# A change to a kernel

A Trainium2 kernel in Tile. Each change is traced through the code before it is run; then its result is given, and at the end why.

## The inputs

From the reference program:

~~~python
kernel_name = 'mk_gnn_preln_d4_gnn_r16_eb39a3'
~~~

The reference program's inputs, by name, type and shape:

~~~text
x: float32 [3125, 64]
src: int32 [100000]
dst: int32 [100000]
edge_attr_32: float32 [100000, 32]
edge_attr_64: float32 [100000, 64]
edge_attr_9: float32 [100000, 9]
edge_type_65: int32 [100000]
L0_gnn_Wq0: float32 [64, 64]
L0_gnn_bq0: float32 [64]
L0_gnn_Wk0: float32 [64, 64]
L0_gnn_bk0: float32 [64]
L0_gnn_Wv0: float32 [64, 64]
L0_gnn_bv0: float32 [64]
L0_gnn_We0: float32 [32, 64]
L0_gnn_Ws0: float32 [64, 64]
L0_gnn_bs0: float32 [64]
L0_gnn_Wq1: float32 [64, 64]
L0_gnn_bq1: float32 [64]
L0_gnn_Wk1: float32 [64, 64]
L0_gnn_bk1: float32 [64]
L0_gnn_Wv1: float32 [64, 64]
L0_gnn_bv1: float32 [64]
L0_gnn_We1: float32 [32, 64]
L0_gnn_Ws1: float32 [64, 64]
L0_gnn_bs1: float32 [64]
L0_gnn_Wq2: float32 [64, 64]
L0_gnn_bq2: float32 [64]
L0_gnn_Wk2: float32 [64, 64]
L0_gnn_bk2: float32 [64]
L0_gnn_Wv2: float32 [64, 64]
L0_gnn_bv2: float32 [64]
L0_gnn_We2: float32 [32, 64]
L0_gnn_Ws2: float32 [64, 64]
L0_gnn_bs2: float32 [64]
L0_gnn_prelu_a: float32 []
L1_gnn_Wq: float32 [64, 128]
L1_gnn_Cqk: float32 [64, 9, 128]
L1_gnn_Cv: float32 [64, 9, 128]
L1_gnn_k_w1: float32 [64, 64]
L1_gnn_k_b1: float32 [64]
L1_gnn_k_w2: float32 [64, 128]
L1_gnn_k_b2: float32 [128]
L1_gnn_v_w1: float32 [64, 64]
L1_gnn_v_b1: float32 [64]
L1_gnn_v_w2: float32 [64, 128]
L1_gnn_v_b2: float32 [128]
L1_gnn_W_out: float32 [128, 64]
L1_gnn_W_self: float32 [64, 64]
L1_gnn_gamma: float32 [64]
L1_gnn_beta: float32 [64]
L2_gnn_w1_l: float32 [64, 64]
L2_gnn_b1: float32 [64]
L2_gnn_w1_r: float32 [64, 64]
L2_gnn_w2_l: float32 [64, 64]
L2_gnn_b2: float32 [64]
L2_gnn_w2_r: float32 [64, 64]
L3_gnn_W: float32 [2, 65, 64, 64]
L3_gnn_root: float32 [2, 64, 64]
L3_gnn_bias: float32 [2, 64]
L3_gnn_res_W: float32 [2, 64, 64]
L3_gnn_res_b: float32 [2, 64]
~~~

## The kernel

This version passes the check below. Parts that the changes do not touch are left out, as marked.

~~~python
import math
from contextlib import ExitStack
import concourse.bass as bass
import concourse.tile as tile
from concourse import mybir
from concourse._compat import with_exitstack
F32 = mybir.dt.float32
BF16 = mybir.dt.bfloat16
I32 = mybir.dt.int32
AF = mybir.ActivationFunctionType
ALU = mybir.AluOpType
AX = mybir.AxisListType
PSUM = bass.MemoryType.PSUM
DRAM = bass.MemoryType.DRAM
P = 128
N = 3125
NP = 125
NT = 25
D = 64
E = 100000
NS = 784
EP = P * NS
G = 16
NG = NS // G
GE = P * G
LASTP = (E - (NG - 1) * GE) // G
LO = 64
HI = 49
QROWS = LO * HI
DE, DS, DF = 32, 9, 64
C32, C64, C9, CK = 0, 32, 96, 105
ROW = 108
OV = 128
R = 65
BIG = 1.0e30
@with_exitstack
def gnn_stack(ctx: ExitStack, tc: tile.TileContext, a: dict, out: bass.AP):
    nc = tc.nc
    V, S, PE, GP = nc.vector, nc.scalar, nc.tensor, nc.gpsimd
    const = ctx.enter_context(tc.tile_pool(name="const", bufs=1))
    node = ctx.enter_context(tc.tile_pool(name="node", bufs=1))
    wts = ctx.enter_context(tc.tile_pool(name="wts", bufs=2))
    dram = ctx.enter_context(tc.tile_pool(name="dram", bufs=1, space=DRAM))
    dcum = ctx.enter_context(tc.tile_pool(name="dcum", bufs=2, space=DRAM))
    def dma(dst, src):
        return nc.sync.dma_start(dst, src)
    def gather(dst, table, idx):
        return GP.indirect_dma_start(
            out=dst, out_offset=None, in_=table,
            in_offset=bass.IndirectOffsetOnAxis(ap=idx, axis=0),
        )
    def bcast_rows(ap, parts):
        n = ap.shape[-1]
        return bass.AP(tensor=ap.tensor, offset=ap.offset, ap=[[0, parts], [1, n]])
    def slots(table, g):
        return table.rearrange("(p j) f -> p j f", p=P)[:, g * G:(g + 1) * G, :]
    diff = const.tile([P, P], I32, name="diff")
    GP.iota(diff, pattern=[[1, P]], base=0, channel_multiplier=-1)
    ident = const.tile([P, P], F32, name="ident")
    V.tensor_scalar(ident, diff, 0.0, None, op0=ALU.is_equal)
    before = const.tile([P, P], F32, name="before")
    V.tensor_scalar(before, diff, 0.0, None, op0=ALU.is_gt)
    after = const.tile([P, P], F32, name="after")
    V.tensor_scalar(after, diff, 0.0, None, op0=ALU.is_lt)
    identb = const.tile([P, P], BF16, name="identb")
    V.tensor_copy(identb, ident)
    ones = const.tile([P, P], F32, name="ones")
    V.memset(ones, 1.0)
    srci = const.tile([P, NS], I32, name="srci")
    dsti = const.tile([P, NS], I32, name="dsti")
    msgi = const.tile([P, NS], I32, name="msgi")
    wrel = const.tile([P, NS], F32, name="wrel")
    typf = const.tile([P, NS], F32, name="typf")
    same = const.tile([P, NS], F32, name="same")
    reset = const.tile([P, NG, 2, G + 1], F32, name="reset")
    prevm = const.tile([P, P], F32, name="prevm")
    prevt = const.tile([P, P], F32, name="prevt")
    prevneg = const.tile([P, P], F32, name="prevneg")
    begi = const.tile([NP, NT], I32, name="begi")
    endi = const.tile([NP, NT], I32, name="endi")
    cari = const.tile([NP, NT], I32, name="cari")
    rcnt = const.tile([NP, NT], F32, name="rcnt")
    tab = dram.tile([EP, ROW], F32, name="tab")
    qx = dram.tile([EP + N, D], F32, name="qx")
    qxf = dram.tile([EP + N, OV], F32, name="qxf")
    offt = dram.tile([HI, LO], F32, name="offt")
    cntt = dram.tile([HI, LO], F32, name="cntt")
    wt = dram.tile([EP, 2 * OV], F32, name="wt")
    sht = dram.tile([NS, 3 * DS, P], BF16, name="sht")
    with tc.tile_pool(name="skey", bufs=1) as kp, tc.tile_pool(name="swork", bufs=2) as wp, tc.tile_pool(
        name="srow", bufs=3
    ) as rp, tc.tile_pool(name="sps", bufs=1, space=PSUM) as pp:
        zeros = kp.tile([P, G, D], F32, name="zeros")
        V.memset(zeros, 0.0)
        onesr = kp.tile([P, LO], F32, name="onesr")
        V.memset(onesr, 1.0)
        iot = kp.tile([P, LO], I32, name="iot")
        GP.iota(iot, pattern=[[1, LO]], base=0, channel_multiplier=0)
        iof = kp.tile([P, LO], F32, name="iof")
        V.tensor_copy(iof, iot)
        keys = {}
        for name, pad in (("dst", N), ("src", 0), ("edge_type_65", 0)):
            t = kp.tile([P, NG, G], I32, name=f"k_{name}")
            V.memset(t[:, NG - 1, :], pad)
            flat = a[name]
            full = flat[0:(NG - 1) * GE].rearrange("(g p j) -> p g j", p=P, j=G)
            for g0 in range(0, NG - 1, 16):
                dma(t[:, g0:g0 + 16, :], full[:, g0:g0 + 16, :])
# ... lines 109 to 111 left out
        dsf = kp.tile([P, NG, G], F32, name="dsf")
        digi = kp.tile([P, NG, G], I32, name="digi")
        lo = kp.tile([P, NG, G], F32, name="lo")
        hi = kp.tile([P, NG, G], F32, name="hi")
# ... lines 116 to 122 left out
        def one_hots(g):
            oh = wp.tile([P, G, HI + LO], BF16, name="oh", tag="oh", bufs=3)
            V.tensor_tensor(oh[:, :, :HI], iof[:, :HI].unsqueeze(1).to_broadcast([P, G, HI]),
                            hi[:, g, :].unsqueeze(2).to_broadcast([P, G, HI]), op=ALU.is_equal)
            V.tensor_tensor(oh[:, :, HI:], iof.unsqueeze(1).to_broadcast([P, G, LO]),
                            lo[:, g, :].unsqueeze(2).to_broadcast([P, G, LO]), op=ALU.is_equal)
            return oh
        ph = pp.tile([HI, LO], F32, name="ph", tag="ph")
# ... lines 131 to 135 left out
        hist = kp.tile([HI, LO], F32, name="hist")
        V.tensor_copy(hist, ph)
        hinc = kp.tile([HI, LO], F32, name="hinc")
        V.tensor_tensor_scan(hinc, onesr[:HI, :], hist, 0.0, op0=ALU.mult, op1=ALU.add)
        po = pp.tile([HI, 2], F32, name="po", tag="ph")
        PE.matmul(po[:, 0:1], lhsT=before[:HI, :HI], rhs=hinc[:, LO - 1:LO], start=True, stop=True)
        hoff = kp.tile([HI, 1], F32, name="hoff")
        V.tensor_copy(hoff, po[:, 0:1])
        hexc = kp.tile([HI, LO], F32, name="hexc")
        V.tensor_sub(hexc, hinc, hist)
        V.tensor_scalar(hexc, hexc, hoff, None, op0=ALU.add)
        dma(offt, hexc)
        dma(cntt, hist)
        posi = kp.tile([P, NG, G], I32, name="posi")
        base = hexc
        for g in range(NG):
            last = g == NG - 1
            np_, ne = (LASTP, LASTP * G) if last else (P, GE)
            rows = rp.tile([P, G, ROW], F32, name="rows", tag="rows")
            dall = wp.tile([P, GE], I32, name="dall", tag="dall")
# ... lines 156 to 169 left out
            pc = pp.tile([HI, G, LO], F32, name="pc", tag="pc")
# ... lines 171 to 177 left out
            free = wp.tile([HI, G, LO], F32, name="free", tag="free")
            V.tensor_tensor(free, pc, base.unsqueeze(1).to_broadcast([HI, G, LO]), op=ALU.add)
            pt = pp.tile([HI, G, P], BF16, name="pt", tag="pt")
            for j in range(G):
                PE.transpose(pt[:, j, :], oh[:, j, :HI], identb)
            oht = wp.tile([HI, G, P], F32, name="oht", tag="oht")
            for b in range(2):
                S.copy(oht[:, b * 8:b * 8 + 8, :], pt[:, b * 8:b * 8 + 8, :])
            pb = pp.tile([P, G, LO], F32, name="pb", tag="pb")
            for j in range(G):
                PE.matmul(pb[:, j, :], lhsT=oht[:, j, :], rhs=free[:, j - 1, :] if j else base, start=True, stop=True)
            sel = wp.tile([P, G, LO], F32, name="sel", tag="sel")
            V.tensor_tensor(sel, pb, oh[:, :, HI:], op=ALU.mult)
            pos = wp.tile([P, G], F32, name="pos", tag="pos")
            V.tensor_reduce(pos, sel, axis=AX.X, op=ALU.add)
            rank = wp.tile([P, G], F32, name="rank", tag="rank")
            dpj = dall.rearrange("q (p j) -> q p j", j=G)
            for j in range(G):
                t = wp.tile([P, P], F32, name="tie", tag="tie")
# ... lines 197 to 207 left out
    with tc.tile_pool(name="fkey", bufs=1) as kp, tc.tile_pool(name="fwork", bufs=2) as wp, tc.tile_pool(
        name="fps", bufs=1, space=PSUM
    ) as pp:
        key = kp.tile([P, NS, 3], F32, name="key")
        dma(key, tab.rearrange("(p j) f -> p j f", p=P)[:, :, CK:CK + 3])
        srcf, dstf = (kp.tile([P, NS], F32, name=n) for n in ("srcf", "dstf"))
# ... lines 214 to 217 left out
        V.scalar_tensor_tensor(msgi, srcf, float(R), typf, op0=ALU.mult, op1=ALU.add)
# ... lines 219 to 225 left out
        ps = pp.tile([P, 2, P], F32, name="pfl", tag="pfl")
        PE.matmul(ps[:, 0, :], lhsT=first.to_broadcast([P, P]), rhs=ident, start=True, stop=True)
        PE.matmul(ps[:, 1, :], lhsT=last.to_broadcast([P, P]), rhs=ident, start=True, stop=True)
        fl = kp.tile([P, 2, P], F32, name="fl")
# ... lines 230 to 233 left out
        off = kp.tile([NP, NT], F32, name="off")
        num = kp.tile([NP, NT], F32, name="num")
        for t, src in ((off, offt), (num, cntt)):
            dma(t, src.rearrange("h l -> (h l)")[0:N].rearrange("(p t) -> p t", t=NT))
        V.tensor_scalar(rcnt, num, 1.0, None, op0=ALU.max)
        V.reciprocal(rcnt, rcnt)
        has, endf, quo, rem, tmp = (kp.tile([NP, NT], F32, name=n) for n in ("has", "endf", "quo", "rem", "ntmp"))
        qi = kp.tile([NP, NT], I32, name="qi")
        GP.iota(qi, pattern=[[1, NT]], base=EP, channel_multiplier=NT)
        V.tensor_copy(quo, qi)
        V.tensor_scalar(has, num, 0.0, None, op0=ALU.is_gt)
# ... lines 245 to 251 left out
        V.tensor_scalar(endf, endf, float(EP), None, op0=ALU.add)
# ... lines 253 to 257 left out
        V.tensor_scalar(tmp, rem, 0.0, None, op0=ALU.is_lt)
        V.tensor_sub(quo, quo, tmp)
        V.tensor_scalar(tmp, rem, float(NS), None, op0=ALU.is_ge)
        V.tensor_add(quo, quo, tmp)
        V.tensor_scalar(tmp, quo, float(NS), None, op0=ALU.mult)
        V.tensor_tensor(tmp, off, tmp, op=ALU.is_lt)
        V.scalar_tensor_tensor(quo, quo, float(-P), tmp, op0=ALU.add, op1=ALU.mult)
        V.tensor_scalar(quo, quo, float(P), None, op0=ALU.add)
        V.tensor_copy(cari, quo)
    x = node.tile([NP, NT, D], F32, name="x")
    h = node.tile([NP, NT, D], F32, name="h")
    eps = node.tile([NP, 1], F32, name="eps")
    V.memset(eps, 1e-5)
    def nodes(ap):
        return ap.rearrange("(p t) d -> p t d", t=NT)
    def store_nodes(dst, src):
        for p0, p1 in ((0, 112), (112, NP)):
            dma(dst[p0:p1], src[p0:p1])
    def layernorm_relu():
        with tc.tile_pool(name="ln", bufs=1) as lp:
            st = lp.tile([NP, 3, NT], F32, name="lnst")
            cen = lp.tile([NP, NT, D], F32, name="lncen")
            sq = lp.tile([NP, NT, D], F32, name="lnsq")
            V.tensor_reduce(st[:, 0, :], x, axis=AX.X, op=ALU.add)
            V.tensor_scalar(st[:, 0, :], st[:, 0, :], 1.0 / D, None, op0=ALU.mult)
            V.tensor_sub(cen, x, st[:, 0, :].unsqueeze(2).to_broadcast([NP, NT, D]))
            S.activation(sq, cen, AF.Square)
            V.tensor_reduce(st[:, 1, :], sq, axis=AX.X, op=ALU.add)
            S.activation(st[:, 2, :], st[:, 1, :], AF.Sqrt, bias=eps, scale=1.0 / D)
            V.reciprocal(st[:, 2, :], st[:, 2, :])
            V.tensor_mul(cen, cen, st[:, 2, :].unsqueeze(2).to_broadcast([NP, NT, D]))
            V.tensor_scalar(h, cen, 0.0, None, op0=ALU.max)
    def transposed(pool, pp, src, w, name, rows=None, bufs=None):
        t = pool.tile([rows or w, NT, NP], F32, name=name)
        if rows:
            V.memset(t[w:rows], 1.0)
        for t0 in range(0, NT, 4):
            n = min(4, NT - t0)
            ps = pp.tile([P, 4, P], F32, name="ptr", tag="ptr", bufs=bufs)
            for i in range(n):
                PE.transpose(ps[:w, i, :NP], src[:, t0 + i, :], ident[:NP, :NP])
            S.copy(t[:w, t0:t0 + n, :], ps[:w, :n, :NP])
        return t
    def spread_queries(pool, qx, qt, qq, group):
        w = qq.shape[-1]
        zq = pool.tile([QROWS - N, w], F32, name="zq")
# ... lines 304 to 313 left out
    def load_queries(qg, qx, qt, g):
        if g:
            dma(qg, slots(qx[0:EP, :], g)[:, :, :])
        else:
            gather(qg[:, 0, :], qt[:], dsti[:, 0:1])
            dma(qg[:, 1:, :], slots(qx[0:EP, :], g)[:, 1:, :])
    def run_on(t, j, s):
        V.scalar_tensor_tensor(t[:, j], t[:, j - 1], same[:, s:s + 1], t[:, j], op0=ALU.mult, op1=ALU.add)
    def fill_queries(qg, prev, g, j0=0, j1=G):
        if j0 == 0 and prev is not None:
            V.scalar_tensor_tensor(qg[:, 0], prev[:, G - 1], same[:, g * G:g * G + 1], qg[:, 0],
                                   op0=ALU.mult, op1=ALU.add)
        for j in range(max(j0, 1), j1):
            run_on(qg, j, g * G + j)
        return qg
    def zero_row(cum, car, zr):
        dma(cum[EP:EP + 1, :], zr)
        dma(car[P:P + 1, :], zr)
    def end_rows(pool, cum, car, w):
        e = pool.tile([NP, NT, w], F32, name="erow")
        c = pool.tile([NP, NT, w], F32, name="crow")
        for t in range(NT):
            gather(e[:, t, :], cum[:], endi[:, t:t + 1])
            gather(c[:, t, :], car[:], cari[:, t:t + 1])
        return e, c
    def edge_softmax(H, VW, groups, name):
        W = VW + 2
        SW = VW + 1
        cum = dcum.tile([EP + 1, H * W], F32, name=f"cum_{name}", tag="cum")
        car = dram.tile([P + 1, H * W], F32, name=f"car_{name}")
        tail = wts.tile([P, H, W], F32, name="tail", tag="tail")
        with tc.tile_pool(name="sm", bufs=3) as sp:
            zr = sp.tile([1, H, W], F32, name="zr", bufs=1)
# ... lines 347 to 350 left out
            def weigh(g, alpha, fill):
# ... lines 352 to 356 left out
                rs = sp.tile([P, 2, H, G + 1], F32, name="rs")
                S.copy(rs, reset[:, g].unsqueeze(2).to_broadcast([P, 2, H, G + 1]))
                m1, mt = (sp.tile([P, H, G + 1], F32, name=n) for n in ("m1", "mt"))
# ... lines 360 to 362 left out
                ew = sp.tile([P, H, G + 1], F32, name="ew")
# ... lines 364 to 366 left out
                data = sp.tile([P, G + 1, H, W], F32, name="data", bufs=2 if H > 2 else 3)
# ... lines 368 to 386 left out
    def carries(car, tail, H, VW):
        W, SW = VW + 2, VW + 1
        with tc.tile_pool(name="cr", bufs=2) as cp, tc.tile_pool(name="crp", bufs=1, space=PSUM) as pp:
            cr = cp.tile([P, H, W], F32, name="cr", bufs=1)
            for i in range(H):
                pm = pp.tile([P, P], F32, name="pm")
                PE.matmul(pm, lhsT=tail[:, i, SW:W].to_broadcast([P, P]), rhs=ident, start=True, stop=True)
                am = cp.tile([P, P], F32, name="am")
# ... lines 395 to 399 left out
                pt = pp.tile([P, P], F32, name="pt")
                PE.transpose(pt, am, ident)
                at = cp.tile([P, P], F32, name="at")
                V.tensor_copy(at, pt)
                pv = pp.tile([P, SW], F32, name="pv")
# ... lines 405 to 407 left out
    def merged(pool, cum, car, H, VW):
        W, SW = VW + 2, VW + 1
# ... lines 410 to 412 left out
        mm = pool.tile([NP, 2, NT, H], F32, name="mm")
        mx = pool.tile([NP, NT, H], F32, name="mx")
        V.tensor_tensor(mx, e[:, :, :, SW], c[:, :, :, SW], op=ALU.max)
        V.tensor_sub(mm[:, 0], e[:, :, :, SW], mx)
        V.tensor_sub(mm[:, 1], c[:, :, :, SW], mx)
        S.activation(mm, mm, AF.Exp)
        for i, t in enumerate((e, c)):
            for k in range(H):
                V.tensor_mul(t[:, :, k, :SW], t[:, :, k, :SW],
                             mm[:, i, :, k:k + 1].to_broadcast([NP, NT, SW]))
        V.tensor_add(e[:, :, :, :SW], e[:, :, :, :SW], c[:, :, :, :SW])
        V.tensor_scalar(mx, e[:, :, :, VW], 1e-16, None, op0=ALU.add)
        V.reciprocal(mx, mx)
        o = pool.tile([NP, NT, H, VW], F32, name="osm")
        for k in range(H):
            V.tensor_mul(o[:, :, k, :], e[:, :, k, :VW], mx[:, :, k:k + 1].to_broadcast([NP, NT, VW]))
        return o
    def edge_sum(pool, table, idx, name, weight=None, beside=iter(())):
        cum = dcum.tile([EP + 1, D], F32, name=f"cum_{name}", tag="cum")
        car = dram.tile([P + 1, D], F32, name=f"car_{name}")
        with tc.tile_pool(name="es", bufs=3) as sp, tc.tile_pool(name="esp", bufs=1, space=PSUM) as pp:
            zr = sp.tile([1, D], F32, name="zr", bufs=1)
            V.memset(zr, 0.0)
            zero_row(cum, car, zr)
            prev = None
            for g in range(NG):
                next(beside, None)
                m = sp.tile([P, G, D], F32, name="msg", bufs=4)
                for j in range(G):
                    gather(m[:, j, :], table, idx[:, g * G + j:g * G + j + 1])
                if weight is not None:
                    V.tensor_mul(m, m, weight[:, g * G:(g + 1) * G].unsqueeze(2).to_broadcast([P, G, D]))
                for j in range(G):
                    if prev is not None:
                        V.scalar_tensor_tensor(m[:, j, :], prev, same[:, g * G + j:g * G + j + 1], m[:, j, :],
                                               op0=ALU.mult, op1=ALU.add)
                    prev = m[:, j, :]
                dma(slots(cum[0:EP, :], g), m)
            pv = pp.tile([P, D], F32, name="pv")
            PE.matmul(pv, lhsT=prevm, rhs=prev, start=True, stop=True)
            cr = sp.tile([P, D], F32, name="cr", bufs=1)
            V.tensor_copy(cr, pv)
            dma(car[0:P, :], cr)
        e, c = end_rows(pool, cum, car, D)
        V.tensor_add(e, e, c)
        return e
    dma(x, nodes(a["x"]))
    layernorm_relu()
    slope = node.tile([NP, 1], F32, name="slope")
    dma(slope, bcast_rows(a["L0_gnn_prelu_a"], NP))
    def edge_weights(cp, ep, pp):
        w1 = cp.tile([P, P], F32, name="w1")
        b1 = cp.tile([P, 1], F32, name="b1")
        w2 = cp.tile([P, OV], F32, name="w2")
        b2 = cp.tile([3, 2, OV], F32, name="b2")
# ... lines 468 to 473 left out
        parts = [cp.tile([3, 2, OV], BF16, name=f"b2p{k}") for k in range(3)]
        acc = cp.tile([3, 2, OV], F32, name="b2acc")
# ... lines 476 to 482 left out
        b2r = cp.tile([3, 2, OV], BF16, name="b2r")
        V.tensor_copy(b2r, acc)
        one3 = cp.tile([3, P], BF16, name="one3")
        V.memset(one3, 1.0)
        zeros = cp.tile([P, 8, OV], F32, name="zeros")
        V.memset(zeros, 0.0)
        rows = sht.rearrange("t k p -> (t k) p")
        for s0 in range(0, NS, 8):
            ef = ep.tile([P, 8, DF + DS], F32, name="ef")
            dma(ef, tab.rearrange("(p j) f -> p j f", p=P)[:, s0:s0 + 8, C64:C64 + DF + DS])
            pe = pp.tile([P, 4, P], F32, name="pe", tag="pe", bufs=2)
            for i in range(4):
                e2 = ep.tile([P, 2, DF], F32, name="e2")
# ... lines 496 to 499 left out
            eT = ep.tile([P, 4, P], F32, name="eT")
            S.copy(eT, pe)
            hid = ep.tile([P, 2, 4, P], F32, name="hid")
            for k in range(2):
                ph = pp.tile([P, 4, P], F32, name="ph", tag="pe", bufs=2)
# ... lines 505 to 508 left out
            s3 = ep.tile([P, 8, 3, DS], BF16, name="s3")
            rest = ep.tile([P, 2, 8, DS], F32, name="srest")
# ... lines 511 to 515 left out
            pst = pp.tile([4 * 3 * DS, 2, P], BF16, name="pst", tag="pe", bufs=2)
            for q in range(2):
                PE.transpose(pst[:, q, :], s3[:, 4 * q:4 * q + 4].rearrange("p j k s -> p (j k s)"), identb)
            sT = ep.tile([4 * 3 * DS, 2, P], BF16, name="sT")
            S.copy(sT, pst)
            for q in range(2):
                t0 = (s0 + 4 * q) * 3 * DS
                dma(rows[t0:t0 + 4 * 3 * DS, :], sT[:, q, :])
            wo = ep.tile([P, 8, 2 * OV], F32, name="wo")
            for i0 in (0, 2):
                pw = [pp.tile([P, 2, 2, OV], F32, name=f"pw{m}") for m in range(2)]
                for m in range(2):
                    PE.matmul(pw[m], lhsT=one3, rhs=b2r[:, m, :].unsqueeze(1).to_broadcast([3, 4, OV]),
                              start=True, stop=False)
                for i in range(2):
                    for k in range(2):
                        for m in range(2):
                            r = slice(m * D, (m + 1) * D)
                            PE.matmul(pw[m][:, i, k, :], lhsT=hid[r, k, i0 + i, :], rhs=w2[r, :], start=False,
                                      stop=(i == 1 and k == 1))
                for m in range(2):
                    S.copy(wo[:, 2 * i0:2 * i0 + 4, m * OV:(m + 1) * OV], pw[m].rearrange("p i k o -> p (i k) o"))
            dma(wt.rearrange("(p j) f -> p j f", p=P)[:, s0:s0 + 8, :], wo)
            dma(qxf[0:EP, :].rearrange("(p j) f -> p j f", p=P)[:, s0:s0 + 8, :], zeros)
            yield
    def transformer(l, H, C, weights):
        w = {k: a[f"L0_gnn_{k}{l}"] for k in ("Wq", "bq", "Wk", "bk", "Wv", "bv", "We", "Ws", "bs")}
        kvt = dram.tile([N, 2 * D], F32, name=f"kvt{l}")
        qt = dram.tile([QROWS, D], F32, name=f"qt{l}")
        skip = wts.tile([NP, NT, D], F32, name="skip", tag="skip")
        we = wts.tile([P, 4, D], F32, name="we", tag="we")
# ... lines 547 to 549 left out
        with tc.tile_pool(name="tn", bufs=1) as tp, tc.tile_pool(name="tnp", bufs=2, space=PSUM) as pp:
            wa = tp.tile([D + 1, 4 * D], F32, name="wa")
            for i, nm in enumerate("kvqs"):
                dma(wa[:D, i * D:(i + 1) * D], w[f"W{nm}"])
                dma(wa[D:D + 1, i * D:(i + 1) * D], w[f"b{nm}"].rearrange("(o d) -> o d", o=1))
            hT = transposed(tp, pp, h, D, "hT", D + 1, bufs=1)
            kv = tp.tile([NP, NT, 2 * D], F32, name="kv")
            qq = tp.tile([NP, NT, D], F32, name="qq")
            for t in range(NT):
                ps = pp.tile([NP, 4 * D], F32, name="pn", tag="pn")
                PE.matmul(ps, lhsT=hT[:, t, :], rhs=wa, start=True, stop=True)
                V.tensor_copy(kv[:, t, :], ps[:, :2 * D])
                S.mul(qq[:, t, :], ps[:, 2 * D:3 * D], 1.0 / math.sqrt(C))
                V.tensor_copy(skip[:, t, :], ps[:, 3 * D:])
            store_nodes(nodes(kvt[:]), kv)
            spread_queries(tp, qx, qt, qq, f"q{l}")
        with tc.tile_pool(name="te", bufs=3) as ep, tc.tile_pool(name="tep", bufs=1, space=PSUM) as pp:
            prevq = [None]
            def group(g):
                for _ in range(1 if g % 3 else 2):
                    next(weights, None)
                kvg = ep.tile([P, G, 2 * D], F32, name="kvg")
                qg = ep.tile([P, G, D], F32, name="qg")
                ea = ep.tile([P, G, DE], F32, name="ea")
                dma(ea, slots(tab, g)[:, :, C32:C32 + DE])
                load_queries(qg, qx, qt, g)
                for j in range(G):
                    s = g * G + j
                    gather(kvg[:, j, :], kvt[:], srci[:, s:s + 1])
                pt = pp.tile([P, 4, P], F32, name="pt")
                for i in range(4):
                    PE.transpose(pt[:, i, :], ea[:, 4 * i:4 * i + 4, :].rearrange("p a f -> p (a f)"), ident)
                eaT = ep.tile([P, 4, P], F32, name="eaT", bufs=2)
                S.copy(eaT, pt)
                prevq[0] = fill_queries(qg, prevq[0], g)
                for b in range(2):
                    pe = pp.tile([P, 2, 4, D], F32, name="pe", bufs=2)
                    for i in range(2):
                        PE.matmul(pe[:, i], lhsT=eaT[:, 2 * b + i, :], rhs=we, start=True, stop=True)
                    kve = kvg[:, 8 * b:8 * b + 8, :].rearrange("p j (k d) -> p j k d", k=2)
                    V.tensor_add(kve, kve, pe.rearrange("p i j d -> p (i j) d").unsqueeze(2).to_broadcast([P, 8, 2, D]))
                prod = ep.tile([P, G, H, C], F32, name="prod", bufs=2)
                V.tensor_mul(prod.rearrange("p g h c -> p g (h c)"), qg, kvg[:, :, :D])
                alpha = ep.tile([P, H, G + 1], F32, name="alpha", bufs=2)
                V.tensor_reduce(alpha[:, :, 1:].rearrange("p h g -> p g h"), prod, axis=AX.X, op=ALU.add)
                def fill(data, wgt):
                    V.tensor_mul(data[:, :, :, :C], kvg[:, :, D:].rearrange("p g (h c) -> p g h c", h=H),
                                 wgt.unsqueeze(3).to_broadcast([P, G, H, C]))
                return alpha, fill
            def groups(weigh):
                for g in range(NG):
                    for _ in weigh(g, *group(g)):
                        pass
            cum, car, tail = edge_softmax(H, C, groups, f"t{l}")
        carries(car, tail, H, C)
        with tc.tile_pool(name="tf", bufs=1) as fp:
            o = merged(fp, cum, car, H, C)
            V.tensor_add(h, skip, o.rearrange("p t h c -> p t (h c)"))
            if l < 2:
                neg = fp.tile([NP, NT, D], F32, name="neg")
                V.tensor_scalar(neg, h, 0.0, slope, op0=ALU.min, op1=ALU.mult)
                V.scalar_tensor_tensor(h, h, 0.0, neg, op0=ALU.max, op1=ALU.add)
            else:
                V.tensor_add(x, x, h)
    with tc.tile_pool(name="ewc", bufs=1) as ewc, tc.tile_pool(name="ew", bufs=2) as ew, tc.tile_pool(
        name="ewp", bufs=1, space=PSUM
    ) as ewp:
        weights = edge_weights(ewc, ew, ewp)
        transformer(0, 2, 32, weights)
        transformer(1, 2, 32, weights)
        transformer(2, 1, 64, weights)
        for _ in weights:
            pass
    def relation_counts(kp, wp, pp):
        dstf = kp.tile([P, NS], F32, name="rdst", tag="rmask")
        V.tensor_copy(dstf, dsti)
        first, last = dstf[:, 0:1], dstf[:, NS - 1:NS]
        isf = kp.tile([P, NS], F32, name="isf", tag="rfwd")
        V.tensor_scalar(isf, dstf, first, None, op0=ALU.is_equal)
        isl = kp.tile([P, NS], F32, name="isl", tag="rbwd")
        V.tensor_scalar(isl, dstf, last, None, op0=ALU.is_equal)
        ends = kp.tile([P, 2, R], F32, name="ends")
        yield
        for r in range(R):
            for i, m in enumerate((isl, isf)):
                t = wp.tile([P, NS], F32, name="fscr", tag="rmask")
                c = V.scalar_tensor_tensor(t, typf, float(r), m, op0=ALU.is_equal, op1=ALU.mult,
                                           accum_out=ends[:, i, r:r + 1])
                if i == 0 and r % 3 == 0:
                    tc.keep_in_program_order(c)
            if r % 3 == 2:
                yield
        pc = pp.tile([P, 2, R], F32, name="pc", tag="pe")
        PE.matmul(pc[:, 0, :], lhsT=prevm, rhs=ends[:, 0, :], start=True, stop=True)
        PE.matmul(pc[:, 1, :], lhsT=prevt, rhs=ends[:, 1, :], start=True, stop=True)
        cin = kp.tile([P, 2, R], F32, name="cin")
        V.tensor_copy(cin, pc)
        link = kp.tile([P, NS + 1], F32, name="link")
        V.memset(link[:, 0:1], 1.0)
        V.tensor_copy(link[:, 1:NS], same[:, 1:])
        V.memset(link[:, NS:], 1.0)
        fs, bs = link[:, :NS], link[:, 1:]
        cnt = wrel
        V.memset(cnt, 2.0)
        yield
        for r in range(R):
            m = wp.tile([P, NS], F32, name="rmask", tag="rmask")
            tc.keep_in_program_order(V.tensor_scalar(m, typf, float(r), None, op0=ALU.is_equal))
            f = wp.tile([P, NS], F32, name="rfwd", tag="rfwd")
            V.tensor_tensor_scan(f, fs, m, cin[:, 0, r:r + 1], op0=ALU.mult, op1=ALU.add)
            b = wp.tile([P, NS], F32, name="rbwd", tag="rbwd")
            V.tensor_tensor_scan(b[:, ::-1], bs[:, ::-1], m[:, ::-1], cin[:, 1, r:r + 1], op0=ALU.mult, op1=ALU.add)
            V.tensor_add(f, f, b)
            V.copy_predicated(cnt, m.bitcast(I32), f)
            yield
        V.tensor_scalar(cnt, cnt, -1.0, None, op0=ALU.add)
        V.reciprocal(cnt, cnt)
    def tensor_field():
        H, DQ = 8, 16
        w = {k: a[f"L1_gnn_{k}"] for k in ("Wq", "Cqk", "Cv", "W_out", "W_self", "gamma", "beta")}
        qt = dram.tile([QROWS, OV], F32, name="qtf")
        xt = dram.tile([N, 2 * D], F32, name="xtf")
        own = wts.tile([NP, NT, D], F32, name="own", tag="skip")
        with tc.tile_pool(name="fn", bufs=1) as tp, tc.tile_pool(name="fnp", bufs=2, space=PSUM) as pp:
            wa = tp.tile([D, OV + D], F32, name="wa")
# ... lines 675 to 679 left out
            qq = tp.tile([NP, NT, OV], F32, name="qq")
            for t in range(NT):
                ps = pp.tile([NP, OV + D], F32, name="pn", tag="pn")
# ... lines 683 to 686 left out
        with tc.tile_pool(name="fw", bufs=1) as cp, tc.tile_pool(name="fe", bufs=2) as ep, tc.tile_pool(
            name="fps", bufs=2, space=PSUM
        ) as pp:
            cc = cp.tile([P, 5, 2 * OV], F32, name="cc")
# ... lines 691 to 696 left out
            want = cp.tile([K3, 5, 2, D], I32, name="want")
            GP.iota(want, pattern=[[2, 5], [1, 2], [0, D]], base=0, channel_multiplier=0)
            V.memset(want[:, 4], DS - 1)
            wantf = cp.tile([K3, 5, 2, D], F32, name="wantf")
            V.tensor_copy(wantf, want)
            ki = cp.tile([K3, 1], I32, name="ki")
            GP.iota(ki, pattern=[[0, 1]], base=0, channel_multiplier=1)
            kf = cp.tile([K3, 3], F32, name="kf")
# ... lines 705 to 708 left out
            seli = cp.tile([K3, 5, 2 * D], BF16, name="seli")
            V.tensor_scalar(seli, wantf.rearrange("k c h d -> k c (h d)"), kf[:, 2:3], None, op0=ALU.is_equal)
            sel = cp.tile([P, 2, 2 * D], BF16, name="sel")
# ... lines 712 to 714 left out
            class Group:
                def __init__(self, g, before):
                    self.g, self.before = g, before
                    self.xg = ep.tile([P, G, 2 * D], F32, name="xg")
                    self.qg = ep.tile([P, G, OV], F32, name="qg")
                    self.kvg = ep.tile([P, G, 2 * OV], F32, name="kvg")
                    self.sh = ep.tile([P, G, P], BF16, name="sh")
                    for c in range(4):
                        dma(self.sh[quarter[c]], sht[g * G:(g + 1) * G].rearrange("t k p -> k t p"))
                    dma(self.kvg, slots(wt, g))
                    load_queries(self.qg, qxf, qt, g)
                    for j in range(G):
                        s = g * G + j
                        gather(self.xg[:, j, :], xt[:], srci[:, s:s + 1])
                def sums(self, weigh):
                    V.tensor_mul(self.kvg[:, :, :OV], self.qg, self.kvg[:, :, :OV])
                    yield
                    alpha = ep.tile([P, H, G + 1], F32, name="alpha")
                    V.tensor_reduce(alpha[:, :, 1:].rearrange("p h g -> p g h"),
                                    self.kvg[:, :, :OV].rearrange("p g (h c) -> p g h c", h=H), axis=AX.X, op=ALU.add)
                    def fill(data, wgt):
                        V.tensor_mul(data[:, :, :, :DQ], self.kvg[:, :, OV:].rearrange("p g (h c) -> p g h c", h=H),
                                     wgt.unsqueeze(3).to_broadcast([P, G, H, DQ]))
                    yield from weigh(self.g, alpha, fill)
            def groups(weigh):
                NQ = NS // 4
                grp, z, pa = {}, {}, {}
                step = iter(())
                for t in range(NQ + 4):
                    if t < NQ:
# ... lines 745 to 747 left out
                        px = pp.tile([P, 4, P], F32, name="px", tag="pb", bufs=5)
                        for i in range(4):
                            PE.transpose(px[:, i, :], cur.xg[:, j0 + i, :], ident)
                        xT = ep.tile([P, 4, P], F32, name="xT")
# ... lines 752 to 758 left out
                    def factors(c):
                        pb = pp.tile([P, 4, P], F32, name="pb", tag="pb", bufs=5)
                        PE.matmul(pb, lhsT=sel[quarter[c], c // 4, :], rhs=cur.sh[quarter[c], j0:j0 + 4, :],
                                  start=True, stop=True)
                        zc = ep.tile([P, 4, P], F32, name="zT", bufs=10)
                        V.tensor_mul(zc, xT, pb)
                        z[t].append(zc)
# ... lines 766 to 769 left out
                    for i in range(4 if 1 <= t < NQ + 1 else 0):
                        if i == 0:
                            pa[t - 1] = [pp.tile([P, 2, 2 * OV], F32, name="pa", bufs=3) for _ in range(2)]
# ... lines 773 to 795 left out
        with tc.tile_pool(name="ff", bufs=1) as fp, tc.tile_pool(name="ffp", bufs=2, space=PSUM) as pp:
            wo = fp.tile([OV, D], F32, name="wo")
# ... lines 798 to 800 left out
            for t0 in range(0, NT, 5):
                ps = pp.tile([NP, 5, D], F32, name="pn", tag="pn")
# ... lines 803 to 805 left out
            part = fp.tile([NP, 2, D], F32, name="part")
            stat = fp.tile([NP, 2, D], F32, name="stat")
            gb = fp.tile([NP, 2, D], F32, name="gb")
            dma(gb[:, 0, :], bcast_rows(w["gamma"], NP))
            dma(gb[:, 1, :], bcast_rows(w["beta"], NP))
            sq = fp.tile([NP, NT, D], F32, name="sq")
            for i, t in enumerate((own, sq)):
                if i:
                    S.activation(sq, own, AF.Square)
                V.tensor_reduce(part[:, i, :], t.rearrange("p t d -> p d t"), axis=AX.X, op=ALU.add)
                ps = pp.tile([NP, D], F32, name="pst", tag="pst", bufs=1)
                PE.matmul(ps, lhsT=ones[:NP, :NP], rhs=part[:, i, :], start=True, stop=True)
                if not i:
                    S.mul(stat[:, 0, :], ps, 1.0 / N)
                    V.tensor_sub(own, own, stat[:, 0, :].unsqueeze(1).to_broadcast([NP, NT, D]))
                else:
                    S.activation(stat[:, 1, :], ps, AF.Sqrt, bias=eps, scale=1.0 / N)
            V.reciprocal(stat[:, 1, :], stat[:, 1, :])
            V.tensor_mul(stat[:, 1, :], stat[:, 1, :], gb[:, 0, :])
            V.tensor_mul(own, own, stat[:, 1, :].unsqueeze(1).to_broadcast([NP, NT, D]))
            V.tensor_add(own, own, gb[:, 1, :].unsqueeze(1).to_broadcast([NP, NT, D]))
            V.tensor_add(x, x, own)
    layernorm_relu()
    tensor_field()
    def sage(l, beside):
        ht = dram.tile([N, D], F32, name=f"ht{l}")
        dma(nodes(ht[:]), h)
        with tc.tile_pool(name="sg", bufs=1) as fp, tc.tile_pool(name="sgp", bufs=2, space=PSUM) as pp:
            wl = fp.tile([2 * D, D], F32, name="wl")
            bb = fp.tile([NP, D], F32, name="bb")
            dma(wl[:D, :], a[f"L2_gnn_w{l}_l"])
            dma(wl[D:, :], a[f"L2_gnn_w{l}_r"])
            dma(bb, bcast_rows(a[f"L2_gnn_b{l}"], NP))
            agg = edge_sum(fp, ht[:], srci, f"s{l}", beside=beside)
            mh = fp.tile([NP, NT, 2 * D], F32, name="mh")
            V.tensor_mul(mh[:, :, :D], agg, rcnt.unsqueeze(2).to_broadcast([NP, NT, D]))
            S.copy(mh[:, :, D:], h)
            mT = transposed(fp, pp, mh, 2 * D, "mT")
            for t0 in range(0, NT, 5):
                ps = pp.tile([NP, 5, D], F32, name="pn", tag="pn")
                for i in range(5):
                    PE.matmul(ps[:, i, :], lhsT=mT[:, t0 + i, :], rhs=wl, start=True, stop=True)
                V.tensor_add(h[:, t0:t0 + 5, :], ps, bb.unsqueeze(1).to_broadcast([NP, 5, D]))
            if l == 1:
                V.tensor_scalar(h, h, 0.0, None, op0=ALU.max)
            else:
                V.tensor_add(x, x, h)
    layernorm_relu()
    with tc.tile_pool(name="rc", bufs=1) as rc, tc.tile_pool(name="rcp", bufs=1, space=PSUM) as rcp:
        counting = relation_counts(rc, rc, rcp)
        sage(1, counting)
        sage(2, counting)
        for _ in counting:
            pass
    def rgcn(l):
        xw = dram.tile([N, R * D], F32, name=f"xw{l}")
        with tc.tile_pool(name="rg", bufs=1) as fp, tc.tile_pool(name="rgp", bufs=2, space=PSUM) as pp:
            own = fp.tile([NP, NT, D], F32, name="own")
            res = fp.tile([NP, NT, D], F32, name="res")
            with tc.tile_pool(name="rw", bufs=1) as rp:
                wr = rp.tile([D, R, D], F32, name="wr")
                dma(wr, a["L3_gnn_W"][l].rearrange("r d k -> d r k"))
                wo = rp.tile([D, 2 * D], F32, name="wo")
                dma(wo[:, :D], a["L3_gnn_root"][l])
                dma(wo[:, D:], a["L3_gnn_res_W"][l])
                bb = rp.tile([NP, 2 * D], F32, name="bb")
                dma(bb[:, :D], bcast_rows(a["L3_gnn_bias"][l], NP))
                dma(bb[:, D:], bcast_rows(a["L3_gnn_res_b"][l], NP))
                hT = transposed(rp, pp, h, D, "hT")
                for t in range(NT):
                    ps = pp.tile([NP, 2 * D], F32, name="po", tag="pn")
                    PE.matmul(ps, lhsT=hT[:, t, :], rhs=wo, start=True, stop=True)
                    V.tensor_add(own[:, t, :], ps[:, :D], bb[:, :D])
                    V.tensor_add(res[:, t, :], ps[:, D:], bb[:, D:])
                    xs = rp.tile([NP, R * D], F32, name="xs", bufs=3)
                    for k, r0 in enumerate(range(0, R, 8)):
                        n = min(8, R - r0) * D
                        pm = pp.tile([NP, 8 * D], F32, name="pm", bufs=3)
                        PE.matmul(pm[:, :n], lhsT=hT[:, t, :], rhs=wr[:, r0:r0 + n // D, :].rearrange("d r k -> d (r k)"),
                                  start=True, stop=True)
                        if k % 2:
                            S.copy(xs[:, r0 * D:r0 * D + n], pm[:, :n])
                        else:
                            V.tensor_copy(xs[:, r0 * D:r0 * D + n], pm[:, :n])
                    store_nodes(nodes(xw[:])[:, t, :], xs)
                V.tensor_scalar(res, res, 0.0, None, op0=ALU.max)
            agg = edge_sum(fp, xw.rearrange("n (r k) -> (n r) k", r=R), msgi, f"r{l}", weight=wrel)
            V.tensor_add(own, own, agg)
            V.scalar_tensor_tensor(h, own, 0.0, res, op0=ALU.max, op1=ALU.add)
    layernorm_relu()
    rgcn(0)
    rgcn(1)
    V.tensor_add(x, x, h)
    dma(nodes(out), x)
_NAMES = (
    ["x", "src", "dst", "edge_attr_32", "edge_attr_64", "edge_attr_9", "edge_type_65"]
    + [f"L0_gnn_{k}{l}" for l in range(3) for k in ("Wq", "bq", "Wk", "bk", "Wv", "bv", "We", "Ws", "bs")]
    + ["L0_gnn_prelu_a"]
# ... lines 904 to 908 left out
def kernel(**inputs):
# ... lines 910 to 914 left out
    for name in _NAMES:
# ... lines 916 to 919 left out
        args[name] = nc.dram_tensor(f"in_{name}_dram", arr.shape, mybir.dt.from_np(arr.dtype), kind="ExternalInput").ap()
    out = nc.dram_tensor("out_dram", (N, D), F32, kind="ExternalOutput").ap()
# ... lines 922 to 926 left out
~~~

## The check

Each version is built for the chip and then run in the instruction-level simulator with its race detector on. The run must end, and the outputs must be finite and agree with the reference within bounds. A version can fail by a data race, a semaphore race, a deadlock, NaN or inf, wrong values, a read of memory that it has not written, or a refusal by the build. The simulator fills memory that was never written with NaN and refuses most reads of bytes that still belong to an earlier tile. Tile gives a tile its slot at its first write; tiles of one tag take their slots in the order in which the code first writes them, while other ready work may be reordered; a deadlock over slots is found when the kernel is built.

## Change 1, to the kernel above

~~~diff
--- before.py
+++ after.py
@@ -33,6 +33,10 @@
 OV = 128
 R = 65
 BIG = 1.0e30
+AC = 3136
+ANC = 7
+AW = AC // ANC
+AROWS = P * NT
 @with_exitstack
 def gnn_stack(ctx: ExitStack, tc: tile.TileContext, a: dict, out: bass.AP):
     nc = tc.nc
@@ -80,12 +84,15 @@
     endi = const.tile([NP, NT], I32, name="endi")
     cari = const.tile([NP, NT], I32, name="cari")
     rcnt = const.tile([NP, NT], F32, name="rcnt")
+    adji = const.tile([P, NS], I32, name="adji")
+    adjv = const.tile([P, NS], F32, name="adjv")
     tab = dram.tile([EP, ROW], F32, name="tab")
     qx = dram.tile([EP + N, D], F32, name="qx")
     qxf = dram.tile([EP + N, OV], F32, name="qxf")
     offt = dram.tile([HI, LO], F32, name="offt")
     cntt = dram.tile([HI, LO], F32, name="cntt")
     wt = dram.tile([EP, 2 * OV], F32, name="wt")
+    adj = dram.tile([AROWS * AC, 1], F32, name="adj")
     sht = dram.tile([NS, 3 * DS, P], BF16, name="sht")
     with tc.tile_pool(name="skey", bufs=1) as kp, tc.tile_pool(name="swork", bufs=2) as wp, tc.tile_pool(
         name="srow", bufs=3
@@ -427,7 +434,7 @@
         for k in range(H):
             V.tensor_mul(o[:, :, k, :], e[:, :, k, :VW], mx[:, :, k:k + 1].to_broadcast([NP, NT, VW]))
         return o
-    def edge_sum(pool, table, idx, name, weight=None, beside=iter(())):
+    def edge_sum(pool, table, idx, name, weight):
         cum = dcum.tile([EP + 1, D], F32, name=f"cum_{name}", tag="cum")
         car = dram.tile([P + 1, D], F32, name=f"car_{name}")
         with tc.tile_pool(name="es", bufs=3) as sp, tc.tile_pool(name="esp", bufs=1, space=PSUM) as pp:
@@ -436,12 +443,10 @@
             zero_row(cum, car, zr)
             prev = None
             for g in range(NG):
-                next(beside, None)
                 m = sp.tile([P, G, D], F32, name="msg", bufs=4)
                 for j in range(G):
                     gather(m[:, j, :], table, idx[:, g * G + j:g * G + j + 1])
-                if weight is not None:
-                    V.tensor_mul(m, m, weight[:, g * G:(g + 1) * G].unsqueeze(2).to_broadcast([P, G, D]))
+                V.tensor_mul(m, m, weight[:, g * G:(g + 1) * G].unsqueeze(2).to_broadcast([P, G, D]))
                 for j in range(G):
                     if prev is not None:
                         V.scalar_tensor_tensor(m[:, j, :], prev, same[:, g * G + j:g * G + j + 1], m[:, j, :],
@@ -538,6 +543,75 @@
             dma(wt.rearrange("(p j) f -> p j f", p=P)[:, s0:s0 + 8, :], wo)
             dma(qxf[0:EP, :].rearrange("(p j) f -> p j f", p=P)[:, s0:s0 + 8, :], zeros)
             yield
+    def adjacency(cp, ep, pp):
+        key = cp.tile([P, NS], F32, name="akey")
+        tmp = cp.tile([P, NS], F32, name="atmp")
+        ti = cp.tile([P, NS], I32, name="ati")
+        V.tensor_copy(key, srci)
+        V.tensor_copy(tmp, dsti)
+        V.scalar_tensor_tensor(key, key, float(AC), tmp, op0=ALU.mult, op1=ALU.add)
+        V.tensor_copy(adji, key)
+        dig = cp.tile([P, 3, NS], BF16, name="adig")
+        place = cp.tile([P, 3, P], BF16, name="aplace")
+        for k in range(3):
+            src = adji
+            if k:
+                V.tensor_scalar(ti, adji, 8 * k, None, op0=ALU.logical_shift_right)
+                src = ti
+            V.tensor_scalar(ti, src, 255, None, op0=ALU.bitwise_and)
+            V.tensor_copy(dig[:, k, :], ti)
+            V.tensor_scalar(place[:, k, :], identb, float(256 ** k), None, op0=ALU.mult)
+        much = cp.tile([P, 2, 2, P], F32, name="amuch")
+        V.memset(much, 1.0)
+        V.memset(much[:, 1, 0, :], 513.0)
+        for b in range(2):
+            V.tensor_scalar(much[:, b, b, :], after, 512.0, 1.0, op0=ALU.mult, op1=ALU.add)
+        zeros = cp.tile([P, AROWS * AC // P // 98], F32, name="azeros")
+        V.memset(zeros, 0.0)
+        flat = adj.rearrange("(p c) o -> p (c o)", p=P)
+        zw = zeros.shape[-1]
+        for q in range(NS // 4):
+            if q < 98:
+                dma(flat[:, q * zw:(q + 1) * zw], zeros)
+            ps = pp.tile([P, 4, P], F32, name="pk")
+            for i in range(4):
+                for k in range(3):
+                    PE.matmul(ps[:, i, :], lhsT=dig[:, k, 4 * q + i:4 * q + i + 1].to_broadcast([P, P]),
+                              rhs=place[:, k, :], start=(k == 0), stop=(k == 2))
+            for i in range(4):
+                s = 4 * q + i
+                t = ep.tile([P, 2, P], F32, name="atie")
+                b = i // 2 * 2
+                V.scalar_tensor_tensor(t, ps[:, b:b + 2, :], key[:, s:s + 1], much[:, i % 2], op0=ALU.is_equal,
+                                       op1=ALU.mult, accum_out=adjv[:, s:s + 1])
+            yield
+        spare = cp.tile([P, 2], F32, name="aspare")
+        GP.iota(ti[:, 0:2], pattern=[[P, 2]], base=N * AC, channel_multiplier=1)
+        V.tensor_copy(spare, ti[:, 0:2])
+        for b in range(2):
+            kb, vb = (t.rearrange("p (s b) -> p s b", b=2)[:, :, b] for t in (key, adjv))
+            tb = tmp.rearrange("p (s b) -> p s b", b=2)[:, :, b]
+            V.tensor_scalar(tb, kb, -1.0, spare[:, b:b + 1], op0=ALU.mult, op1=ALU.add)
+            V.scalar_tensor_tensor(tb, vb, 512.0, tb, op0=ALU.is_ge, op1=ALU.mult)
+        V.tensor_add(key, key, tmp)
+        V.tensor_copy(adji, key)
+    added = []
+    def after_added(ins):
+        for st in added:
+            tc.add_manual_dep(ins, st.name, mybir.DependencyInfo(mybir.DependencyClass.Sync, mybir.DependencyReason.DATA),
+                              reason="sums into the same places")
+    def add_adjacent(s):
+        two = []
+        for k in (s, s + 1):
+            st = GP.indirect_dma_start(
+                out=adj[:], out_offset=bass.IndirectOffsetOnAxis(ap=adji[:, k:k + 1], axis=0),
+                in_=adjv[:, k:k + 1], in_offset=None, compute_op=ALU.add,
+            )
+            if two and s:
+                tc.declare_no_dep(st.ins, two[0], reason="no place occurs twice in two slots")
+            after_added(st.ins)
+            two.append(st.ins)
+        added[:] = two
     def transformer(l, H, C, weights):
         w = {k: a[f"L0_gnn_{k}{l}"] for k in ("Wq", "bq", "Wk", "bk", "Wv", "bv", "We", "Ws", "bs")}
         kvt = dram.tile([N, 2 * D], F32, name=f"kvt{l}")
@@ -567,7 +641,8 @@
             prevq = [None]
             def group(g):
                 for _ in range(1 if g % 3 else 2):
-                    next(weights, None)
+                    for work in weights:
+                        next(work, None)
                 kvg = ep.tile([P, G, 2 * D], F32, name="kvg")
                 qg = ep.tile([P, G, D], F32, name="qg")
                 ea = ep.tile([P, G, DE], F32, name="ea")
@@ -614,12 +689,13 @@
     with tc.tile_pool(name="ewc", bufs=1) as ewc, tc.tile_pool(name="ew", bufs=2) as ew, tc.tile_pool(
         name="ewp", bufs=1, space=PSUM
     ) as ewp:
-        weights = edge_weights(ewc, ew, ewp)
+        weights = edge_weights(ewc, ew, ewp), adjacency(ewc, ew, ewp)
         transformer(0, 2, 32, weights)
         transformer(1, 2, 32, weights)
         transformer(2, 1, 64, weights)
-        for _ in weights:
-            pass
+        for work in weights:
+            for _ in work:
+                pass
     def relation_counts(kp, wp, pp):
         dstf = kp.tile([P, NS], F32, name="rdst", tag="rmask")
         V.tensor_copy(dstf, dsti)
@@ -639,7 +715,7 @@
                     tc.keep_in_program_order(c)
             if r % 3 == 2:
                 yield
-        pc = pp.tile([P, 2, R], F32, name="pc", tag="pe")
+        pc = pp.tile([P, 2, R], F32, name="pc", tag="ptr")
         PE.matmul(pc[:, 0, :], lhsT=prevm, rhs=ends[:, 0, :], start=True, stop=True)
         PE.matmul(pc[:, 1, :], lhsT=prevt, rhs=ends[:, 1, :], start=True, stop=True)
         cin = kp.tile([P, 2, R], F32, name="cin")
@@ -726,6 +802,8 @@
                     for j in range(G):
                         s = g * G + j
                         gather(self.xg[:, j, :], xt[:], srci[:, s:s + 1])
+                        if j % 2:
+                            add_adjacent(s - 1)
                 def sums(self, weigh):
                     V.tensor_mul(self.kvg[:, :, :OV], self.qg, self.kvg[:, :, :OV])
                     yield
@@ -827,34 +905,48 @@
             V.tensor_add(x, x, own)
     layernorm_relu()
     tensor_field()
-    def sage(l, beside):
-        ht = dram.tile([N, D], F32, name=f"ht{l}")
-        dma(nodes(ht[:]), h)
-        with tc.tile_pool(name="sg", bufs=1) as fp, tc.tile_pool(name="sgp", bufs=2, space=PSUM) as pp:
-            wl = fp.tile([2 * D, D], F32, name="wl")
-            bb = fp.tile([NP, D], F32, name="bb")
-            dma(wl[:D, :], a[f"L2_gnn_w{l}_l"])
-            dma(wl[D:, :], a[f"L2_gnn_w{l}_r"])
-            dma(bb, bcast_rows(a[f"L2_gnn_b{l}"], NP))
-            agg = edge_sum(fp, ht[:], srci, f"s{l}", beside=beside)
-            mh = fp.tile([NP, NT, 2 * D], F32, name="mh")
-            V.tensor_mul(mh[:, :, :D], agg, rcnt.unsqueeze(2).to_broadcast([NP, NT, D]))
-            S.copy(mh[:, :, D:], h)
-            mT = transposed(fp, pp, mh, 2 * D, "mT")
-            for t0 in range(0, NT, 5):
-                ps = pp.tile([NP, 5, D], F32, name="pn", tag="pn")
-                for i in range(5):
-                    PE.matmul(ps[:, i, :], lhsT=mT[:, t0 + i, :], rhs=wl, start=True, stop=True)
-                V.tensor_add(h[:, t0:t0 + 5, :], ps, bb.unsqueeze(1).to_broadcast([NP, 5, D]))
-            if l == 1:
-                V.tensor_scalar(h, h, 0.0, None, op0=ALU.max)
-            else:
-                V.tensor_add(x, x, h)
+    def sage(l, sp, fp, pp, beside):
+        wl = fp.tile([D, 2, D], F32, name="wl")
+        bb = fp.tile([NP, D], F32, name="bb")
+        dma(wl[:, 0, :], a[f"L2_gnn_w{l}_l"])
+        dma(wl[:, 1, :], a[f"L2_gnn_w{l}_r"])
+        dma(bb, bcast_rows(a[f"L2_gnn_b{l}"], NP))
+        acc = [pp.tile([D, AW], F32, name=f"acc{c}") for c in range(ANC)]
+        for s in range(NT):
+            next(beside, None)
+            rows = sp.tile([P, AC], F32, name="adjr")
+            after_added(dma(rows, adj.rearrange("(p t c) o -> p t (c o)", t=NT, c=AC)[:, s, :]).ins)
+            for c in range(ANC):
+                PE.matmul(acc[c], lhsT=h[:, s, :], rhs=rows[:NP, c * AW:(c + 1) * AW], start=(s == 0), stop=(s == NT - 1))
+        own = fp.tile([NP, NT, D], F32, name="own")
+        hT = transposed(fp, pp, h, D, "hT")
+        for t0 in range(0, NT, 5):
+            ps = pp.tile([NP, 5, D], F32, name="pn", tag="ptr")
+            for i in range(5):
+                PE.matmul(ps[:, i, :], lhsT=hT[:, t0 + i, :], rhs=wl[:, 1, :], start=True, stop=True)
+            V.tensor_add(own[:, t0:t0 + 5, :], ps, bb.unsqueeze(1).to_broadcast([NP, 5, D]))
+        agg = fp.tile([D, AC], F32, name="agg")
+        for c in range(ANC):
+            (S.copy if c % 2 else V.tensor_copy)(agg[:, c * AW:(c + 1) * AW], acc[c])
+        for c, t0 in enumerate(range(0, NT, 5)):
+            ps = pp.tile([NP, 5, D], F32, name=f"acc{c}")
+            for i in range(5):
+                PE.matmul(ps[:, i, :], lhsT=agg[:, t0 + i:N:NT], rhs=wl[:, 0, :], start=True, stop=True)
+            o = own[:, t0:t0 + 5, :]
+            m = fp.tile([NP, 5, D], F32, name="mean", bufs=2)
+            V.tensor_mul(m, ps, rcnt[:, t0:t0 + 5].unsqueeze(2).to_broadcast([NP, 5, D]))
+            V.tensor_add(h[:, t0:t0 + 5, :], o, m)
+        if l == 1:
+            V.tensor_scalar(h, h, 0.0, None, op0=ALU.max)
+        else:
+            V.tensor_add(x, x, h)
     layernorm_relu()
-    with tc.tile_pool(name="rc", bufs=1) as rc, tc.tile_pool(name="rcp", bufs=1, space=PSUM) as rcp:
-        counting = relation_counts(rc, rc, rcp)
-        sage(1, counting)
-        sage(2, counting)
+    with tc.tile_pool(name="rc", bufs=1) as rc, tc.tile_pool(name="sa", bufs=4) as sa, tc.tile_pool(
+        name="sg", bufs=1
+    ) as sg, tc.tile_pool(name="sgp", bufs=1, space=PSUM) as sgp:
+        counting = relation_counts(rc, rc, sgp)
+        sage(1, sa, sg, sgp, counting)
+        sage(2, sa, sg, sgp, counting)
         for _ in counting:
             pass
     def rgcn(l):
@@ -889,7 +981,7 @@
                             V.tensor_copy(xs[:, r0 * D:r0 * D + n], pm[:, :n])
                     store_nodes(nodes(xw[:])[:, t, :], xs)
                 V.tensor_scalar(res, res, 0.0, None, op0=ALU.max)
-            agg = edge_sum(fp, xw.rearrange("n (r k) -> (n r) k", r=R), msgi, f"r{l}", weight=wrel)
+            agg = edge_sum(fp, xw.rearrange("n (r k) -> (n r) k", r=R), msgi, f"r{l}", wrel)
             V.tensor_add(own, own, agg)
             V.scalar_tensor_tensor(h, own, 0.0, res, op0=ALU.max, op1=ALU.add)
     layernorm_relu()
~~~

### Trace

1. The diff, hunk by hunk.
- Constants: `AC` 3136, `ANC` 7, `AW` 448, `AROWS` 3200.
- `const` gains `adji` and `adjv`; DRAM gains `adj` of 3200 × 3136 floats.
- `edge_sum` loses `beside`, and `weight` becomes mandatory.
- New `adjacency` generator (pools `ewc`, `ew`, PSUM tag `pk`), `after_added` and `add_adjacent` (accumulating scatters into `adj`).
- `group` and the final drain step two generators.
- `pc` moves to tag `ptr`.
- `Group` calls `add_adjacent(s - 1)` on odd `j`.
- `sage` becomes a dense product over `adj`, with PSUM tags `acc0` to `acc6` and `ptr`.
- `rgcn` passes `wrel` by position.

2. Do the PSUM banks fit? `ewp` holds `pe` ×2, `pw0`, `pw1` and now `pk` (2048 B): 5 banks. Beside it, `tnp` has `ptr` ×1 and `pn` ×2, `tep` has `pt` and `pe` ×2, and `crp` has `pm`, `pt`, `pv`. Each brings the total to exactly 8. `sgp` holds seven `acc` tags (1792 B each) and `ptr`, again 8. `pc` takes no ninth bank because it now shares `ptr`.

3. Does SBUF fit? Bytes per partition in the transformer edge phase:
- `const` 36,504, `node` about 12,864, `wts` 16,000.
- `ewc` 9,504 plus 20,160 new.
- `ew` 2 × 19,728 = 39,456.
- `te` 55,568, `sm` about 16,200.

The sum is about 206,250. The Trainium skill, "SBUF — State Buffer", gives about 208 KiB usable, so about 6.6 KB remain. The `tensor_field` edge phase goes from about 198,900 to 205,200. `sage` holds 4 × 12,544 for `adjr` and stays far lower. Parts of edge_weights, weigh and groups are left out, so these sums cover printed tiles only.

4. Are the keys exact? `key = src * 3136 + dst` is at most 3124 × 3136 + 3125 = 9,799,989, below 2^24. Three bytes hold it. Digits 0 to 255 and places 1, 256 and 65536 are exact in bf16. The matmul gives `ps[p, i, n]` = the sum over k of `dig[n, k, slot] * 256**k`, which is `key[n, 4q + i]`. Group i closes at k = 2 before group i + 1 starts, so the later `start` clears bits of finished sums only and their data stays. All four `i` are written before the first read.

5. Does the duplicate count come out right? `diff[p, n] = n - p`, so `after` marks n < p.
- For even slots, `much[:, 0]` weighs its own slot 513 at n < p and 1 elsewhere, and the partner slot 1.
- For odd slots, `much[:, 1]` weighs the even slot 513 everywhere and its own slot 513 at n < p.

The first holder of a key in the pair therefore sums to the pair's count, at most 256. Every other holder reaches at least 513. As an example, take one key at (p 3, s 0), (p 9, s 0) and (p 1, s 1). The sums are 3, 515 and 1027, so only the first stays below 512, and it carries 3. The instruction has one PSUM tensor input, and `much` and the pointer scalar `key` start at partition 0.

6. Where do the other holders go? `tb = spare - kb`, masked by `vb >= 512`, and `key += tmp` turns the key into `spare` = 9,800,000 + p + 128b. These are 256 distinct places in row 3125, which is partition 125 and t = 0 of the `rows` view. The matmul reads `rows[:NP]`, partitions 0 to 124. Padding edges (`dst` = N, `src` = 0) give key 3125, which is column 3125 of row 0, and `agg[:, t0 + i:N:NT]` stops at 3124. Both halves of `tmp` are rewritten before the add.

7. Is `adj` fully written before use? `zeros` has 3200 × 3136 / 128 / 98 = 800 columns, and `flat` is 78,400 = 98 × 800 wide. Trips q = 0 to 97 cover it, q = 97 ending at 78,400. Each layer steps the generators 17 × 2 + 32 = 66 times, 198 in all. `adjacency` yields 196 times, so call 197 traces the tail with the final `V.tensor_copy(adji, key)`, before `tensor_field`.

8. Can the scatters race? The Trainium skill, "DMA: Bandwidth & Descriptors", requires unique indices within one scatter and a wait between accumulating DMAs on the same bytes.
- `add_adjacent` gets s = 0, 2, ..., 782, the same pairs (4q + b, 4q + b + 1) as in step 5.
- For s = 0, `if two and s` is false. The first scatter follows the 98 zero fills by the tracked write on `adj`, and the second follows the first.
- For s = 2 through 782, `declare_no_dep` frees the two scatters from each other. `after_added(st.ins)` ties each to both scatters of the earlier pair, since `added[:] = two` is set only after the loop.
- Within a pair all 256 indices differ, by steps 5 and 6.
- The loads in both `sage` calls pass through `after_added` and so wait on slots 782 and 783, which follow the whole chain.

No two unordered DMAs name one element.

9. Are the values of `sage` the same as before? Node n = 25p + t in `h`, and `(p t c)` puts row src = 25p + t at `rows[p]` for s = t. So `acc[c][d, dst]` sums count × `h[src, d]` over s = 0 to 24, one group per bank, with `start` at 0 and `stop` at 24. `agg[:, t::25]` gives 125 columns in p order, times `wl[:, 0, :]`, then scaled per row by `rcnt`. Row scaling commutes with the product. `own` = h · w_r + `bb`, from an `hT` traced before `h` is overwritten.

10. Can the slots deadlock? `relation_counts` yields once, then 21 times for r = 2 to 62, so `pc` is written at s = 22 of `sage(1)`. It needs only `ends`, and `V.tensor_copy(cin, pc)` frees it. The `ptr` tiles of `transposed` and `pn` follow in trace order, each freed by its own copy or add. The second `acc0` to `acc4` tiles wait on the `agg` copies traced above them. `sage(2)` waits on tiles whose readers all lie in `sage(1)`. The copies alternate ScalarE and VectorE over different banks. The removed `edge_sum` calls carried only tracked waits, those on `ht`, `cum` and `car` among them, and `ht` is gone. `rgcn` is the one remaining caller and supplies five arguments.

11. Weighing. No step reached a fault. Space is tight, with PSUM at 8 of 8 banks and SBUF about 6.6 KB under the limit, so a refusal by the build is the first possible failure but is not shown by the printed lines. The riskiest new access is the pair of unordered accumulating scatters into `adj`. It is closed by the redirect `V.scalar_tensor_tensor(tb, vb, 512.0, tb, ...)`, which makes the pair's indices distinct, and by `after_added(st.ins)` between pairs. The version is expected to pass.

Verdict before the run: it passes the check (chance of passing: 72 in 100).

### Result

The version passed the check.

## Why change 1 passed

A near version failed with a data race:

~~~text
RaceCondition: Single-core race (core 0)
READ(adj_102) without proper synchronization with prior op WRITE(adj_102) that updates DMASW1_49 to 6656, but this READ only waited on DMASW1_49 >= 6640. Both are SDMA packets (numbered per (queue, engine) ring, over the whole run, in the order their producers registered them): prior is packet #3321 on SWDGE queue 0 (qPoolDynamic) engine 3; current is packet #3327 on SWDGE queue 0 (qPoolDynamic) engine 3: same ring (engine 3), but no packet from #3321 up to (not including) #3327 carries DMB, and a bit on the later packet itself orders nothing before it. Remedy: DMB on the earlier packet (or on [cut]
[cut]
~~~

From that version to this one:

~~~diff
--- before.py
+++ after.py
@@ -596,4 +596,21 @@
         V.tensor_add(key, key, tmp)
         V.tensor_copy(adji, key)
+    added = []
+    def after_added(ins):
+        for st in added:
+            tc.add_manual_dep(ins, st.name, mybir.DependencyInfo(mybir.DependencyClass.Sync, mybir.DependencyReason.DATA),
+                              reason="sums into the same places")
+    def add_adjacent(s):
+        two = []
+        for k in (s, s + 1):
+            st = GP.indirect_dma_start(
+                out=adj[:], out_offset=bass.IndirectOffsetOnAxis(ap=adji[:, k:k + 1], axis=0),
+                in_=adjv[:, k:k + 1], in_offset=None, compute_op=ALU.add,
+            )
+            if two and s:
+                tc.declare_no_dep(st.ins, two[0], reason="no place occurs twice in two slots")
+            after_added(st.ins)
+            two.append(st.ins)
+        added[:] = two
     def transformer(l, H, C, weights):
         w = {k: a[f"L0_gnn_{k}{l}"] for k in ("Wq", "bq", "Wk", "bk", "Wv", "bv", "We", "Ws", "bs")}
@@ -786,12 +803,6 @@
                         s = g * G + j
                         gather(self.xg[:, j, :], xt[:], srci[:, s:s + 1])
-                        for k in (s - 1, s) if j % 2 else ():
-                            st = GP.indirect_dma_start(
-                                out=adj[:], out_offset=bass.IndirectOffsetOnAxis(ap=adji[:, k:k + 1], axis=0),
-                                in_=adjv[:, k:k + 1], in_offset=None, compute_op=ALU.add,
-                            )
-                            group = f"adj{s}"
-                            tc.declare_no_dep(st.ins, group=group, reason="no place occurs twice in two slots")
-                            tc.add_to_no_dep_group(group, st.ins)
+                        if j % 2:
+                            add_adjacent(s - 1)
                 def sums(self, weigh):
                     V.tensor_mul(self.kvg[:, :, :OV], self.qg, self.kvg[:, :, :OV])
@@ -905,5 +916,5 @@
             next(beside, None)
             rows = sp.tile([P, AC], F32, name="adjr")
-            dma(rows, adj.rearrange("(p t c) o -> p t (c o)", t=NT, c=AC)[:, s, :])
+            after_added(dma(rows, adj.rearrange("(p t c) o -> p t (c o)", t=NT, c=AC)[:, s, :]).ins)
             for c in range(ANC):
                 PE.matmul(acc[c], lhsT=h[:, s, :], rhs=rows[:NP, c * AW:(c + 1) * AW], start=(s == 0), stop=(s == NT - 1))
~~~

The weak place is the 784 accumulating scatters into `adj`. The Trainium skill, "DMA: Bandwidth & Descriptors", gives the rule. An accumulate reads its destination and writes it later, one ring does not order a DMA's read or write after an earlier DMA's write, and the later DMA must wait on the earlier one's completion semaphore. Inside a pair the redirect to `spare` makes all 256 indices differ, so `declare_no_dep` is sound. Successive pairs can share places: a repeated edge, or a `spare` place. `after_added(st.ins)` makes each scatter wait on both scatters of the pair before.

The near version freed each pair through the group `f"adj{s}"` and added no such wait. Its READ of `adj` is on the SWDGE queue, where only the scatters touch `adj`, so it is an accumulate's read. It waited for `DMASW1_49 >= 6640`, while the WRITE raises the semaphore to 6656: one DMA's 16 short. The message does not name the pair. Likely a scatter waited on only one of the previous two. The message agrees with the skill on ring order. It offers a DMB bit as remedy, while the skill says those bits are set inside the descriptor generators, which leaves the author the semaphore.

`after_added` on the `adjr` loads covers the same gap after slots 782 and 783; no run of a version lacking only that is shown. The pass settles nothing about the chip.

The trace in hindsight. Step 8 decided it: distinct indices inside a pair, `after_added(st.ins)` between pairs. Step 10 is false in "It needs only `ends`": the `pc` matmuls also read `prevm` and `prevt`. This is harmless, since both are `const` tiles that the same matmuls read in the version before the change. These numbers recount: about 206,250 B of SBUF against about 208 KiB, 198 generator steps, and sums 3, 515 and 1027. Step 3 rested on printed tiles only, and the clean build settles that SBUF and the 8 PSUM banks fit. Step 6 (padding edges in `srci`, `dsti`) and step 8 (the order of `Group` construction in `groups`) rested on left-out lines. Step 8's order after the zero fills was a guess about Tile's tracking, which the race detector accepted.

To carry over. When a change frees two accumulating DMAs into one tensor from each other with `declare_no_dep`, check that their indices are all distinct. Then check that every later access to the bytes they write is ordered after both of them, since one queue does not order a read or a write after an earlier write.
